# A change to a kernel

A Trainium2 kernel in raw Bass. Each change is traced through the code before it is run; then its result is given, and at the end why.

## The inputs

From the reference program:

~~~python
kernel_name = 'mk_decoder_preln_d2_seqx_r8_c6e62e'
~~~

The reference program's inputs, by name, type and shape:

~~~text
x: float32 [32, 128, 128]
ctx_1024: float32 [32, 128, 128]
L0_attn_w_q: float32 [128, 128]
L0_attn_w_k: float32 [128, 128]
L0_attn_w_v: float32 [128, 128]
L0_attn_w_o: float32 [128, 128]
L0_attn_rel_bias_table: float32 [32, 16]
L0_xattn_Wq: float32 [1024, 128]
L0_xattn_bq: float32 [1024]
L0_xattn_Wk: float32 [1024, 128]
L0_xattn_bk: float32 [1024]
L0_xattn_Wv: float32 [1024, 128]
L0_xattn_bv: float32 [1024]
L0_xattn_Wo: float32 [128, 1024]
L0_xattn_bo: float32 [128]
L0_ffn_Wg: float32 [128, 8]
L0_ffn_bg: float32 [8]
L0_ffn_W1: float32 [8, 128, 512]
L0_ffn_b1: float32 [8, 512]
L0_ffn_W2: float32 [8, 512, 128]
L0_ffn_b2: float32 [8, 128]
L0_ffn_gamma: float32 [128]
L0_ffn_beta: float32 [128]
L1_attn_w_q: float32 [1024, 128]
L1_attn_w_kv: float32 [128, 128]
L1_attn_w_out: float32 [128, 1024]
L1_attn_ln_g: float32 [128]
L1_attn_ln_b: float32 [128]
L1_attn_lno_g: float32 [128]
L1_attn_lno_b: float32 [128]
L1_xattn_Wq: float32 [128, 128]
L1_xattn_bq: float32 [128]
L1_xattn_Wk: float32 [128, 128]
L1_xattn_bk: float32 [128]
L1_xattn_Wv: float32 [128, 128]
L1_xattn_bv: float32 [128]
L1_xattn_Wo: float32 [128, 128]
L1_xattn_bo: float32 [128]
L1_ffn_expert_sel: float32 [64, 128]
L1_ffn_keys: float32 [64, 128, 128]
L1_ffn_values: float32 [64, 128, 128]
~~~

## The kernel

This version passes the check below. Parts that the changes do not touch are left out, as marked.

~~~python
from collections import namedtuple
from contextlib import ExitStack, contextmanager
import numpy as np
import concourse.bass as bass
from concourse import mybir
# ... lines 6 to 11 stand in the diff
ACT = mybir.ActivationFunctionType
AX_X = mybir.AxisListType.X
P = 128
NSEQ = 32
H = 16
DH = P // H
HG = 4
NG = H // HG
REP = 4
VW = 32
HID = 1024
HC = HID // P
EPS = 1e-5
# ... lines 25 to 28 left out
        self.sem = [nc.alloc_semaphore(f"{phase_name}_{name}_{s}") for s in range(slots)]
        self.per_turn, self.credit = per_turn, credit
    def at(self, turn, item=0):
        return turn * self.per_turn + (item + 1 + self.credit)
@contextmanager
def phase(nc):
    before = nc.snapshot_sems()
# ... lines 36 to 47 left out
def open_stages(eng, *opened):
    for stage in opened:
        for s in stage.sem:
            eng.sem_inc(s, stage.credit)
class Steps:
    def __init__(self, eng, sem, turn=0, per_turn=0):
        self.eng, self.sem, self.turn, self.per_turn, self.n, self.base = eng, sem, turn, per_turn, 0, 0
# ... lines 55 to 58 left out
    def after(self, n=None):
# ... lines 60 to 71 left out
    for engine, stage, length, follows in tasks:
# ... lines 73 to 75 left out
        at = first = max([0] + [end[f] for f in follows])
# ... lines 77 to 99 left out
def run(eng, order, turns, stages, steps=None, per_turn=0):
    def call(name, s, i, group):
        stages[name](s, i) if group is None else stages[name](s, i, group)
    for name, s, late, group in order:
        if not late:
            call(name, s, 0, group)
    with eng.Fori(1, turns) as i:
        if steps:
            steps.enter(i - 1, per_turn)
        for name, s, late, group in order:
            call(name, s, i - 1 if late else i, group)
    if steps:
        steps.leave(turns - 1)
    for name, s, late, group in order:
        if late:
            call(name, s, turns - 1, group)
def norm_stats(dve, steps, gate, x, stat, mom, done):
    steps.mark(dve.bn_stats(stat, x))
    steps.after()
    dve.sem_inc(gate, 1)
    steps.mark(dve.bn_aggr(mom, stat))
    steps.after()
    dve.tensor_scalar(mom[:, 1:2], mom[:, 1:2], EPS, None, ALU.add).then_inc(done, 1)
# ... lines 123 to 125 left out
def layer0_attention(nc, a, xres, scratch):
    SL = 4
    TURNS = NSEQ // SL
    PERIOD = 14.5
    LATENCY = 0.3
    with phase(nc) as ctx:
        def sb(name, shape, dt=F32):
            return ctx.enter_context(nc.sbuf_tensor(name, shape, dt))
        def sem(name):
            return nc.alloc_semaphore(name)
# ... lines 136 to 153 left out
        rstd = sb("rstd", [P, SL])
        xn, xt = sb("xn", [P, SL, P]), sb("xt", [P, SL, P])
# ... lines 156 to 158 left out
        nmx, eh = sb("nmx", [P, SL, H]), sb("eh", [P, SL, H * P])
        pt = sb("pt", [P, SL, H * P])
        rcp = sb("rcp", [P, SL, H])
        ao, aot = sb("ao", [P, SL, P]), sb("aot", [P, SL, P])
        cx, ct = sb("cx", [P, SL, P]), sb("ct", [P, SL, P])
        gk, vo, ex = sb("gk", [P, SL, P]), sb("vo", [P, SL, P]), sb("ex", [P, SL, P])
# ... lines 165 to 170 left out
        consts, consts_g, act_consts = sem("consts"), sem("consts_g"), sem("act_consts")
        vsteps, vgate, tgate = sem("vsteps"), sem("vgate"), sem("tgate")
        ctx_in = Stage(nc, "a0", "ctx_in", SL)
        t = stages(nc, "a0", SL, (
            "var", "rstd", "xn", "xt_ps", "xt", "v_ps", "v", "qk",
            "o_ps", "o", "ot_ps", "ao", "aot_ps", "aot", "x1_ps", "x1",
            "c_ps", "c", "g_ps", "g", "s_ps", "vo_ps", "e", "vo", "x2_ps", "colmax"), ("sh_ps", "nmx", "eh", "pt_ps", "pt"), ("qk_ps", "high"))
        def normed(n, before):
            return [("dve", ("norm", n), 0.75, before), ("pool", ("power", n), 0.5, [("dve", ("norm", n))]),
                    ("dve", ("centre", n), 0.3, [("pool", ("power", n))]),
                    ("pe", ("turn", n), 0.25, [("dve", ("centre", n))]),
                    ("act", ("turned", n), 0.2, [("pe", ("turn", n))])]
        order = timetable(
# ... lines 184 to 189 left out
            [task for g in range(NG) for task in (
                ("pe", ("scores", g), 0.7, [("dve", "split")] if g == 0 else [("act", "value")] if g == 1 else
                 [("act", ("exps", g - 2))]),
                ("dve", ("row_max", g), 0.65, [("pe", ("scores", g))]),
                ("act", ("exps", g), 1.1, [("dve", ("row_max", g))]))] +
            [task for g in range(NG) for task in (
                ("pe", ("turn_weights", g), 0.5,
                 [("act", ("exps", g)), ("act", ("exps", g + 2) if g < 2 else ("weights", g - 2))]),
                ("act", ("weights", g), 0.5, [("pe", ("turn_weights", g))]))] +
            [("pe", ("weigh", g), 0.45, [("act", ("weights", NG - 1))]) for g in range(NG)] +
            [("act", "heads", 0.5, [("pe", ("weigh", g)) for g in range(NG)]),
             ("pe", "turn_heads", 0.5, [("act", "heads")]),
             ("dve", "divide", 0.55, [("pe", "turn_heads")]),
             ("pe", "turn_out", 0.25, [("dve", "divide")]),
# ... lines 204 to 219 left out
        def _(sp):
# ... lines 221 to 239 left out
            open_stages(sp, ctx_in)
            with sp.Fori(0, TURNS) as i:
# ... lines 242 to 245 left out
        def _(pool):
            pool.memset(neghalf[:, :], -0.5).then_inc(consts_g, 1)
            pool.memset(ones[:, :], 1.0).then_inc(consts_g, 1)
            pool.memset(va[:, :, :, DH + 1:VW], 0.0).then_inc(consts_g, 1)
            pool.memset(va[:, :, :, DH:DH + 1], 1.0).then_inc(consts_g, 1)
            pool.wait_ge(consts_g, 4)
            open_stages(pool, t.rstd)
            def power(s, i, n):
                pool.wait_ge(t.var.sem[s], i * 2 + (n + 2))
                pool.tensor_tensor(rstd[:, s:s + 1], mom[:, s, 1:2], neghalf[:, :],
                                   ALU.pow).then_inc(t.rstd.sem[s], 1)
            run(pool, order["pool"], TURNS, {"power": power})
        @block.vector
        def _(dve):
            open_stages(dve, t.var, t.xn, t.qk, t.nmx, t.colmax, t.ao, t.vo, t.x1)
            dve.wait_ge(w_in, 16 * 18)
            dve.tensor_scalar(wq[:, :], wq[:, :], DH ** -0.5, None, ALU.mult).then_inc(consts, 1)
# ... lines 263 to 268 left out
            sc = 64 ** -0.5
            dve.wait_ge(fold_ps, 1)
            dve.wait_ge(consts_g, 4)
            dve.tensor_scalar(wqk[:, :], bank[1][0][:, 0:P], sc, None, ALU.mult).then_inc(fold_ready, 1)
            dve.tensor_scalar(ucol[:, :], bank[1][0][:, P:P + 1], sc, None, ALU.mult).then_inc(fold_ready, 1)
            dve.tensor_scalar(wr[:, :], ones[:, :], bank[1][0][:, P + 1:P + 2], sc, ALU.mult,
                              ALU.mult).then_inc(fold_ready, 1)
            dve.tensor_scalar(crow[:, :], ones[0:1, :], bank[1][1][0:1, P:P + 1], sc, ALU.mult,
                              ALU.mult).then_inc(fold_ready, 1)
# ... lines 278 to 281 left out
            def norm(s, i, n):
                if n:
                    dve.wait_ge(t.x1.sem[s], t.x1.at(i))
                dve.sem_inc(vgate, 1)
                steps.mark(dve.bn_stats(stat[:, s, :], xres[:, i * SL + s, :]))
                steps.after()
                dve.sem_inc(vgate, 1)
                steps.mark(dve.bn_aggr(mom[:, s, :], stat[:, s, :]))
                steps.after()
                dve.tensor_scalar(mom[:, s, 1:2], mom[:, s, 1:2], EPS, None,
                                  ALU.add).then_inc(t.var.sem[s], 1)
            def centre(s, i, n):
                dve.wait_ge(t.rstd.sem[s], i * 2 + (n + 2))
                dve.sem_inc(vgate, 1)
                dve.tensor_scalar(xn[:, s, :], xres[:, i * SL + s, :], mom[:, s, 0:1], rstd[:, s:s + 1],
                                  ALU.subtract, ALU.mult).then_inc(t.xn.sem[s], 1)
            def split(s, i):
                dve.wait_ge(t.high.sem[s], t.high.at(i, 0))
                dve.scalar_tensor_tensor(qs[:, s, :], qh[:, s, :], lowq[:, 0:1], bank[s][1][:, :],
                                         ALU.mult, ALU.add)
                dve.wait_ge(t.high.sem[s], t.high.at(i, 1))
                dve.scalar_tensor_tensor(ks[:, s, :], kh[:, s, :], lowk[:, 0:1], bank[s][0][:, :],
                                         ALU.mult, ALU.add).then_inc(t.qk.sem[s], 1)
            def row_max(s, i, g):
                dve.wait_ge(t.sh_ps.sem[s], t.sh_ps.at(i, g))
                dve.tensor_reduce(nmx[:, s, g * HG:(g + 1) * HG],
                                  bank[s][g % 2][:, :].rearrange("p (h k) -> p h k", h=HG),
                                  AX_X, ALU.max, negate=True).then_inc(t.nmx.sem[s], 1)
            def divide(s, i):
# ... lines 311 to 314 left out
                dve.tensor_tensor(ao[:, s, :].rearrange("p (h d) -> p h d", h=H), o[:, :, 0:DH],
                                  rcp[:, s, :].unsqueeze(2).to_broadcast([P, H, DH]),
                                  ALU.mult).then_inc(t.ao.sem[s], 1)
            def add1(s, i):
                dve.wait_ge(t.x1_ps.sem[s], t.x1_ps.at(i))
                dve.sem_inc(vgate, 1)
                dve.tensor_tensor(xres[:, i * SL + s, :], xres[:, i * SL + s, :], bank[s][1][:, 0:P],
                                  ALU.add).then_inc(t.x1.sem[s], 1)
            def col_max(s, i):
                dve.wait_ge(t.s_ps.sem[s], t.s_ps.at(i))
                dve.tensor_reduce(nmax[:, s:s + 1], bank[s][0][:, 0:P], AX_X, ALU.max,
                                  negate=True).then_inc(t.colmax.sem[s], 1)
            def scale_v(s, i):
# ... lines 328 to 331 left out
                dve.tensor_scalar(vo[:, s, :], bank[s][1][:, 0:P], einv[:, s:s + 1], None,
                                  ALU.mult).then_inc(t.vo.sem[s], 1)
            def add2(s, i):
                dve.wait_ge(t.x2_ps.sem[s], t.x2_ps.at(i))
                dve.sem_inc(vgate, 1)
                dve.tensor_tensor(xres[:, i * SL + s, :], xres[:, i * SL + s, :], bank[s][0][:, 0:P], ALU.add)
            run(dve, order["dve"], TURNS, {
                "norm": norm, "centre": centre, "split": split, "row_max": row_max,
                "divide": divide, "add1": add1, "col_max": col_max, "scale_v": scale_v, "add2": add2}, steps, SL * 6)
        @block.scalar
        def _(act):
            open_stages(act, t.xt, t.high, t.v, t.eh, t.pt, t.o, t.aot, t.c, t.g, t.e)
            act.wait_ge(consts_g, 4)
# ... lines 345 to 357 left out
            def exps(s, i, g):
                act.wait_ge(t.nmx.sem[s], t.nmx.at(i, g))
                for h in range(g * HG, (g + 1) * HG):
                    m = act.activation(eh[:, s, h * P:(h + 1) * P], bank[s][g % 2][:, h % HG * P:(h % HG + 1) * P],
                                       ACT.Exp, bias=nmx[:, s, h:h + 1])
# ... lines 363 to 379 left out
            def exp_cols(s, i):
                act.wait_ge(t.colmax.sem[s], t.colmax.at(i))
                act.activation(ex[:, s, :], bank[s][0][:, 0:P], ACT.Exp, bias=nmax[:, s:s + 1],
                               accum_out=esum[:, s:s + 1]).then_inc(t.e.sem[s], 1)
            run(act, order["act"], TURNS, {
                "turned": turned, "high": high, "value": value, "exps": exps, "weights": weights,
                "heads": heads, "out_turned": out_turned, "ctx_turned": ctx_turned, "keys": keys, "exp_cols": exp_cols})
        @block.tensor
        def _(pe):
            open_stages(pe, t.xt_ps, t.qk_ps, t.v_ps, t.sh_ps, t.pt_ps, t.o_ps, t.ot_ps, t.aot_ps,
# ... lines 390 to 409 left out
            pe.wait_ge(consts_g, 4)
            pe.wait_ge(bias_in, 32)
            def turn(s, i, n):
                pe.wait_ge(t.xn.sem[s], i * 2 + (n + 2))
                pe.transpose(bank[s][0][:, 0:P], xn[:, s, :], ident[:, :]).then_inc(t.xt_ps.sem[s], 1)
# ... lines 415 to 425 left out
            def scores(s, i, g):
                if g == 1:
                    pe.wait_ge(t.v.sem[s], t.v.at(i))
                    pe.sem_inc(tgate, 1)
                if g >= 2:
                    pe.wait_ge(t.eh.sem[s], t.eh.at(i, g - 2))
                    pe.sem_inc(tgate, 1)
# ... lines 433 to 465 left out
            def turn_out(s, i):
                pe.wait_ge(t.ao.sem[s], t.ao.at(i))
                pe.transpose(bank[s][0][:, 0:P], ao[:, s, :], ident[:, :]).then_inc(t.aot_ps.sem[s], 1)
# ... lines 469 to 499 left out
def normed_and_turned(nc, ctx, name, xres, xall, number_of_experts):
    TG = 4
    GROUPS = NSEQ // TG
    RING = 4
    PER_BANK = 512 // number_of_experts
    NL = -(-NSEQ // PER_BANK)
    def sb(n, shape, dt=F32):
        return ctx.enter_context(nc.sbuf_tensor(f"{name}_{n}", shape, dt))
    def sem(n):
        return nc.alloc_semaphore(f"{name}_{n}")
    ident, neghalf = sb("ident", [P, P]), sb("neghalf", [P, NSEQ])
    stat, mom, rstd = sb("stat", [P, NSEQ, 6]), sb("mom", [P, NSEQ, 2]), sb("rstd", [P, NSEQ])
    xn, xt = sb("xn", [P, NSEQ, P]), sb("xt", [P, NSEQ, P])
    turned = [ctx.enter_context(nc.psum_tensor(f"{name}_turned{b}", [P, 512], F32)) for b in range(RING)]
    logits = [ctx.enter_context(nc.psum_tensor(f"{name}_logits{b}", [P, 512], F32)) for b in range(NL)]
    w_in, pow_ready, stats_done, aggr_done, var_ready, rstd_ready, xn_ready = (
        sem("w_in"), sem("neghalf_ready"), sem("stats_done"), sem("aggr_done"), sem("var"), sem("rstd_ready"),
# ... lines 517 to 523 left out
    def pool_part(pool):
# ... lines 525 to 527 left out
        pool.tensor_tensor(rstd[:, :], mom[:, :, 1], neghalf[:, :], ALU.pow).then_inc(rstd_ready, 1)
    def dve_part(dve):
# ... lines 530 to 537 left out
        dve.tensor_scalar(mom[:, :, 1], mom[:, :, 1], EPS, None, ALU.add).then_inc(var_ready, 1)
# ... lines 539 to 576 left out
def layer0_routing(nc, a, xres, xall, acc, weight, xs):
    E, TG = 8, 4
    with phase(nc) as ctx:
        def sb(name, shape, dt=F32):
            return ctx.enter_context(nc.sbuf_tensor(f"r0_{name}", shape, dt))
        def sem(name):
            return nc.alloc_semaphore(f"r0_{name}")
# ... lines 584 to 587 left out
        logit, top, idx = sb("logit", [P, NSEQ, E]), sb("top", [P, NSEQ, 8]), sb("idx", [P, NSEQ, 8], U32)
# ... lines 589 to 613 left out
        def _(dve):
# ... lines 615 to 624 left out
            dve.tensor_tensor(gap[:, :], top[:, :, 1], top[:, :, 0], ALU.subtract).then_inc(gap_ready, 1)
# ... lines 626 to 645 left out
            dve.tensor_tensor(weight[:, :, :], weight[:, :, :], second[:, :, :], ALU.add).then_inc(weight_ready, 1)
            for g in range(n.groups):
                dve.wait_ge(bias_ps, g + 1)
                dve.tensor_tensor(n.rows(acc, g), n.rows(n.xn, g), by_bias[g % 2][:, :], ALU.add).then_inc(acc_ready, 1)
# ... lines 650 to 684 left out
def experts(nc, ctx_name, w1_dram, w2_dram, b1_dram, weight, xall, acc, n_experts, chunks, func):
    SL = 2
    TG = 4
    GROUPS = NSEQ // TG
    UP, DOWN = 4, 4
    TURNS = n_experts // SL
    N = SL * GROUPS
    RING, LEAD = (8, 3) if chunks == 1 else (2, 1)
    by_pool = [chunks == 1 and g % 4 != 3 for g in range(N)]
    SPLIT_AT = 2
    with phase(nc) as ctx:
        def sb(name, shape, dt=F32):
            return ctx.enter_context(nc.sbuf_tensor(f"{ctx_name}_{name}", shape, dt))
        def sem(name):
            return nc.alloc_semaphore(f"{ctx_name}_{name}")
# ... lines 700 to 712 left out
        w_high, w_split, pgate = sem("w_high"), sem("w_split"), sem("pgate")
# ... lines 714 to 731 left out
        def _(sp):
            sp.sem_inc(added, N)
# ... lines 734 to 743 left out
        def _(pool):
            pool.sem_inc(w_split, SL)
            def split_weights(i, s):
                pool.wait_ge(w_in[s], i * 32 + 32)
                pool.wait_ge(added, i * N + (s + 1) * GROUPS)
                pool.sem_inc(pgate, 1)
# ... lines 750 to 765 left out
        def _(pe):
            pe.sem_inc(up_ps, UP)
            pe.sem_inc(down_ps, RING)
# ... lines 769 to 801 left out
        def _(act):
            act.sem_inc(hidden_ready, UP)
            with act.Fori(0, TURNS) as i:
# ... lines 805 to 819 left out
        def _(dve):
            dve.sem_inc(mine_ready, 1)
            def add(i, n):
# ... lines 823 to 828 left out
                for k in range(TG):
                    q = g * TG + k
                    m = dve.scalar_tensor_tensor(acc[:, q, :], down[n % DOWN][:, k * P:(k + 1) * P],
                                                 mine[:, s, q:q + 1], acc[:, q, :], ALU.mult, ALU.add)
                m.then_inc(added, 1)
            def step(i, n, last):
# ... lines 835 to 837 left out
                add(i, n)
# ... lines 839 to 842 left out
def layer1_self_attention(nc, a, xres, acc):
    SL = 4
    TURNS = NSEQ // SL
# ... lines 846 to 849 left out
    with phase(nc) as ctx:
        def sb(name, shape, dt=F32):
            return ctx.enter_context(nc.sbuf_tensor(f"s1_{name}", shape, dt))
        def sem(name):
            return nc.alloc_semaphore(f"s1_{name}")
# ... lines 855 to 862 left out
        stat, mom, rstd = sb("stat", [P, SL, 6]), sb("mom", [P, SL, 2]), sb("rstd", [P, SL])
        y, xn, xt = sb("y", [P, SL, P]), sb("xn", [P, SL, P]), sb("xt", [P, SL, P])
        qt, kt, va = sb("qt", [P, SL, HC, P]), sb("kt", [P, SL, P]), sb("va", [P, SL, D + 1])
        nmx, ex = sb("nmx", [P, SL, H]), sb("ex", [P, SL, H * P])
        pt, rcp = sb("pt", [P, SL, H * P]), sb("rcp", [P, SL, H])
        ao, aot = sb("ao", [P, SL, HID]), sb("aot", [P, SL, HC, P])
        bank = [[ctx.enter_context(nc.psum_tensor(f"s1_bank{s}{b}", [P, 512], F32)) for b in range(2)]
                for s in range(SL)]
        w_in, consts_g, consts, vsteps, vgate, tgate = (
            sem("w_in"), sem("consts_g"), sem("consts"), sem("vsteps"), sem("vgate"), sem("tgate"))
        t = stages(nc, "s1", SL, (
            "var", "rstd", "xn", "xt_ps", "xt", "qa_ps", "qb_ps", "qa", "qb", "kv_ps", "kv",
            "aot_ps", "aota", "aotb", "out_ps", "ffn_added", "x_normed"), ("s_ps", "nmx", "e", "pt_ps", "pt", "o_ps", "ao"))
        NLOADS = 11
        def normed(n, before, use, length):
            return [("dve", ("norm", n), 0.75, before), ("pool", ("power", n), 0.5, [("dve", ("norm", n))]),
                    ("dve", (use, n), length, [("pool", ("power", n))])]
        order = timetable(
# ... lines 881 to 889 left out
            [task for g in range(NG) for task in (
                ("pe", ("scores", g), 1.1, ([("act", "keys_values")] + [("dve", "queries_b")] if g < 2 else
                                            [("act", ("exps", g - 2))])),
                ("dve", ("row_max", g), 0.65, [("pe", ("scores", g))]),
                ("act", ("exps", g), 1.1, [("dve", ("row_max", g))]))] +
            [task for g in range(NG) for task in (
                ("pe", ("turn_weights", g), 0.5,
                 [("act", ("exps", g)), ("act", ("exps", g + 2) if g < 2 else ("weights", g - 2))]),
                ("act", ("weights", g), 0.5, [("pe", ("turn_weights", g))]))] +
            [task for g in range(NG) for task in (
                ("pe", ("weigh", g), 0.9, [("act", ("weights", g + 2))] if g < 2 else [("dve", ("divide", g - 2))]),
                ("dve", ("divide", g), 0.65, [("pe", ("weigh", g))]))] +
            [("pe", "turn_out", 0.95, [("dve", ("divide", NG - 1))]),
# ... lines 903 to 908 left out
        def _(sp):
# ... lines 910 to 914 left out
            for n, src in enumerate((a.L0_ffn_gamma, a.L0_ffn_beta, a.L1_attn_lno_g, a.L1_attn_lno_b)):
                sp.dma_start(rows[:, n, :], src.rearrange("(a d) -> a d", a=1).to_broadcast([P, P])).then_inc(w_in, 16)
        @block.gpsimd
        def _(pool):
            pool.memset(neghalf[:, :], -0.5).then_inc(consts_g, 1)
            pool.memset(va[:, :, D:D + 1], 1.0).then_inc(consts_g, 1)
            pool.wait_ge(consts_g, 2)
            open_stages(pool, t.rstd)
            def power(s, i, n):
                pool.wait_ge(t.var.sem[s], i * NORMS + (n + 2))
                pool.tensor_tensor(rstd[:, s:s + 1], mom[:, s, 1:2], neghalf[:, :],
                                   ALU.pow).then_inc(t.rstd.sem[s], 1)
            run(pool, order["pool"], TURNS, {"power": power})
        @block.vector
        def _(dve):
            open_stages(dve, t.var, t.xn, t.qb, t.nmx, t.ao, t.aotb, t.ffn_added, t.x_normed)
            dve.wait_ge(w_in, 16 * (NLOADS + 1))
            dve.wait_ge(consts_g, 2)
            dve.tensor_copy(identb[:, :], ident[:, :]).then_inc(consts, 1)
            dve.tensor_copy(mask[:, :, :], mask_f[:, :].unsqueeze(1).to_broadcast([P, HG, P])).then_inc(consts, 1)
            dve.tensor_scalar(wq[:, :], wq[:, :], 1.0 / D, None, ALU.mult).then_inc(consts, 1)
            steps = Steps(dve, vsteps)
            def normed_rows(s, i, n):
                return (acc[:, i * SL + s, :], xres[:, i * SL + s, :], xn[:, s, :], bank[s][0][:, 0:P])[n]
            def norm(s, i, n):
# ... lines 940 to 945 left out
                dve.sem_inc(vgate, 1)
                norm_stats(dve, steps, vgate, normed_rows(s, i, n), stat[:, s, :], mom[:, s, :], t.var.sem[s])
            def centred(s, i, n, dst):
                dve.wait_ge(t.rstd.sem[s], i * NORMS + (n + 2))
                dve.sem_inc(vgate, 1)
                return dve.tensor_scalar(dst, normed_rows(s, i, n), mom[:, s, 0:1], rstd[:, s:s + 1],
                                         ALU.subtract, ALU.mult)
            def centre(s, i, n):
                done = t.x_normed if n == 1 else t.xn
                centred(s, i, n, xn[:, s, :]).then_inc(done.sem[s], 1)
            def gain_and_add(s, i, n):
# ... lines 957 to 959 left out
                steps.mark(dve.tensor_tensor(y[:, s, :], y[:, s, :], rows[:, gain, :], ALU.mult))
                steps.after()
                steps.mark(dve.tensor_tensor(y[:, s, :], y[:, s, :], rows[:, gain + 1, :], ALU.add))
                steps.after()
                dve.sem_inc(vgate, 1)
                added = dve.tensor_tensor(x, x, y[:, s, :], ALU.add)
# ... lines 966 to 971 left out
            def row_max(s, i, g):
                dve.wait_ge(t.s_ps.sem[s], t.s_ps.at(i, g))
                dve.tensor_reduce(nmx[:, s, g * HG:(g + 1) * HG],
                                  bank[s][g % 2][:, :].rearrange("p (h k) -> p h k", h=HG),
                                  AX_X, ALU.max, negate=True).then_inc(t.nmx.sem[s], 1)
            def divide(s, i, g):
# ... lines 978 to 981 left out
                dve.tensor_tensor(ao[:, s, g * HG * D:(g + 1) * HG * D].rearrange("p (h d) -> p h d", h=HG),
                                  o[:, :, 0:D], rcp[:, s, g * HG:(g + 1) * HG].unsqueeze(2).to_broadcast([P, HG, D]),
                                  ALU.mult).then_inc(t.ao.sem[s], 1)
# ... lines 985 to 988 left out
            run(dve, order["dve"], TURNS, {
                "norm": norm, "centre": centre, "gain_and_add": gain_and_add, "queries_b": queries_b,
                "row_max": row_max, "divide": divide, "out_b": out_b}, steps, SL * 18)
        @block.scalar
        def _(act):
            open_stages(act, t.xt, t.qa, t.kv, t.e, t.pt, t.aota)
# ... lines 995 to 1007 left out
            def exps(s, i, g):
                act.wait_ge(t.nmx.sem[s], t.nmx.at(i, g))
                for h in range(g * HG, (g + 1) * HG):
                    m = act.activation(ex[:, s, h * P:(h + 1) * P], bank[s][g % 2][:, h % HG * P:(h % HG + 1) * P],
                                       ACT.Exp, bias=nmx[:, s, h:h + 1])
# ... lines 1013 to 1020 left out
            run(act, order["act"], TURNS, {
                "turned": turned, "queries_a": queries_a, "keys_values": keys_values, "exps": exps,
                "weights": weights, "out_a": out_a})
        @block.tensor
        def _(pe):
            open_stages(pe, t.xt_ps, t.qa_ps, t.qb_ps, t.kv_ps, t.s_ps, t.pt_ps, t.o_ps, t.aot_ps,
# ... lines 1027 to 1029 left out
            pe.wait_ge(consts_g, 2)
            def turn(s, i):
                pe.wait_ge(t.xn.sem[s], t.xn.at(i))
                pe.transpose(bank[s][0][:, 0:P], xn[:, s, :], ident[:, :]).then_inc(t.xt_ps.sem[s], 1)
# ... lines 1034 to 1046 left out
            def scores(s, i, g):
# ... lines 1048 to 1052 left out
                pe.sem_inc(tgate, 1)
# ... lines 1054 to 1061 left out
            def turn_weights(s, i, g):
# ... lines 1063 to 1066 left out
                for j in range(HG):
                    h = g * HG + j
                    m = pe.transpose(bank[s][g % 2][:, j * P:(j + 1) * P], ex[:, s, h * P:(h + 1) * P], ident[:, :])
                m.then_inc(t.pt_ps.sem[s], 1)
            def weigh(s, i, g):
                if g < 2:
                    pe.wait_ge(t.pt.sem[s], t.pt.at(i, NG - 2 + g))
                else:
                    pe.wait_ge(t.ao.sem[s], t.ao.at(i, g - 2))
# ... lines 1076 to 1080 left out
            def turn_out(s, i):
                pe.wait_ge(t.ao.sem[s], t.ao.at(i, NG - 1))
                for c in range(HC):
                    m = pe.transpose(bank[s][c // 4][:, c % 4 * P:(c % 4 + 1) * P], ao[:, s, c * P:(c + 1) * P],
# ... lines 1085 to 1092 left out
            run(pe, order["pe"], TURNS, {
                "turn": turn, "queries": queries, "keys_values": keys_values, "scores": scores,
                "turn_weights": turn_weights, "weigh": weigh, "turn_out": turn_out,
                "project_out": project_out})
def layer1_cross_attention(nc, a, xres):
    SL = 4
    TURNS = NSEQ // SL
    PERIOD = 19.0
    LATENCY = 0.35
    KEEP = P // 10
    NBIAS = 2 * P
    COPIES = {"qh": (0, 1), "ql": (2, 3), "kh": (0, 2), "kl": (1, 3)}
    with phase(nc) as ctx:
        def sb(name, shape, dt=F32):
            return ctx.enter_context(nc.sbuf_tensor(f"c1_{name}", shape, dt))
        def sem(name):
            return nc.alloc_semaphore(f"c1_{name}")
# ... lines 1110 to 1113 left out
        left1, left2 = sb("left1", [1, NBIAS]), sb("left2", [1, NBIAS])
        bias = sb("bias", [3, NBIAS], BF16)
        onesb = sb("onesb", [3, P], BF16)
        ident, neghalf = sb("ident", [P, P]), sb("neghalf", [P, 1])
        stat, mom, rstd = sb("stat", [P, SL, 6]), sb("mom", [P, SL, 2]), sb("rstd", [P, SL])
        xn, xt = sb("xn", [P, SL, P]), sb("xt", [P, SL, P])
        cx, ct = sb("cx", [P, SL, P]), sb("ct", [P, SL, P])
        qh, kh = sb("qh", [P, SL, P], F16), sb("kh", [P, SL, P], F16)
        ql, kl = sb("ql", [P, SL, P], F16), sb("kl", [P, SL, P], F16)
        qs, ks = sb("qs", [P, SL, 4 * P], F16), sb("ks", [P, SL, 4 * P], F16)
        va, ot = sb("va", [P, SL, H, VW]), sb("ot", [P, SL, NG * P])
        sc = sb("sc", [P, SL, H * P])
        rest = sb("rest", [P, SL, HG, P])
# ... lines 1127 to 1133 stand in the diff
        picks = sem("picks")
        w_in, consts_g, parts_ready, bias_in, vsteps, vgate, tgate = (
            sem("w_in"), sem("consts_g"), sem("parts"), sem("bias_in"), sem("vsteps"), sem("vgate"), sem("tgate"))
        ctx_in = Stage(nc, "c1", "ctx_in", SL)
        t = stages(nc, "c1", SL, (
            "var", "rstd", "xn", "xt_ps", "xt", "c_ps", "c", "q_ps", "k_ps", "qs_ps", "ks_ps", "v_ps", "qh", "kh", "low", "v", "qk",
            "o_ps", "o", "ot_ps", "ao", "aot_ps", "aot", "x_ps"), ("s_ps", "s", "top8", "nmx", "rest", "next8", "over", "e", "kept", "pt_ps", "pt"))
        order = timetable(
            [("dve", "norm", 0.75, []),
             ("pool", "power", 0.50, [("dve", "norm")]),
             ("dve", "centre", 0.30, [("pool", "power")]),
             ("pe", "turn", 0.40, [("dve", "centre")]),
             ("act", "turned", 0.40, [("pe", "turn")]),
             ("pe", "project", 1.00, [("act", "turned")]),
             ("act", "high", 0.60, [("pe", "project")]),
             ("dve", "low", 0.70, [("act", "high")]),
             ("pe", "spread", 1.70, [("dve", "low")]),
             ("act", "spread", 1.20, [("pe", "spread")]),
             ("pe", "value", 0.40, [("act", "spread")]),
# ... lines 1153 to 1164 stand in the diff
                ("act", ("weights", g), 0.50, [("pe", ("turn_weights", g))]))] +
            [("pe", ("weigh", g), 0.45, [("act", ("weights", NG - 1))]) for g in range(NG)] +
            [("act", "heads", 0.6, [("pe", ("weigh", g)) for g in range(NG)]),
             ("pe", "turn_heads", 0.5, [("act", "heads")]),
             ("dve", "divide", 0.55, [("pe", "turn_heads")]),
             ("pe", "turn_out", 0.25, [("dve", "divide")]),
             ("act", "out_turned", 0.25, [("pe", "turn_out")]),
             ("pe", "project_out", 0.40, [("act", "out_turned")]),
             ("dve", "add", 0.25, [("pe", "project_out")])], PERIOD, LATENCY, SL)
        block = ctx.enter_context(nc.Block())
        @block.sync
        def _(sp):
            for dst, src in ((wv, a.c1_wv), (wo, a.c1_wo), (brow, a.c1_bias[:, 8 * P:10 * P]), (ident, a.ident)):
# ... lines 1178 to 1182 left out
                                 ).then_inc(w_in, 16)
            for dst, src in ((bq, a.L1_xattn_bq), (bk, a.L1_xattn_bk)):
                sp.dma_start(dst[:, :], src.rearrange("(p a) -> p a", a=1)).then_inc(w_in, 16)
            sp.wait_ge(parts_ready, 6)
            sp.dma_start(bias[:, :], parts[:, :, :]).then_inc(bias_in, 16)
            open_stages(sp, ctx_in)
            with sp.Fori(0, TURNS) as i:
                for s in range(SL):
                    sp.wait_ge(t.c_ps.sem[s], t.c_ps.at(i, -1))
                    sp.dma_start(cx[:, s, :], a.ctx_1024[i * SL + s]).then_inc(ctx_in.sem[s], 16)
        @block.gpsimd
        def _(pool):
            pool.memset(neghalf[:, :], -0.5).then_inc(consts_g, 1)
# ... lines 1196 to 1216 stand in the diff
            dve.tensor_scalar(wq[:, :], wq[:, :], DH ** -0.5, None, ALU.mult)
            dve.tensor_scalar(bq[:, :], bq[:, :], DH ** -0.5, None, ALU.mult).then_inc(parts_ready, 1)
            dve.wait_ge(parts_ready, 1)
            dve.wait_ge(picks, len(COPIES))
            for part, copies in COPIES.items():
                for copy in copies:
                    dve.tensor_copy(pick[part][:, :, :, copy, :],
                                    ident[:, :].rearrange("p (g j d) -> p j g d", g=NG, j=HG)).then_inc(picks, 1)
            dve.tensor_copy(parts[:, 0, :], brow[:, :]).then_inc(parts_ready, 1)
            dve.wait_ge(parts_ready, 2)
            dve.tensor_tensor(left1[:, :], brow[:, :], parts[:, 0, :], ALU.subtract).then_inc(parts_ready, 1)
            dve.wait_ge(parts_ready, 3)
            dve.tensor_copy(parts[:, 1, :], left1[:, :]).then_inc(parts_ready, 1)
# ... lines 1230 to 1234 left out
            def norm(s, i):
                dve.sem_inc(vgate, 1)
                norm_stats(dve, steps, vgate, xres[:, i * SL + s, :], stat[:, s, :], mom[:, s, :], t.var.sem[s])
            def centre(s, i):
                dve.wait_ge(t.rstd.sem[s], t.rstd.at(i))
                dve.sem_inc(vgate, 1)
                dve.tensor_scalar(xn[:, s, :], xres[:, i * SL + s, :], mom[:, s, 0:1], rstd[:, s:s + 1],
                                  ALU.subtract, ALU.mult).then_inc(t.xn.sem[s], 1)
            def low(s, i):
                dve.wait_ge(t.qh.sem[s], t.qh.at(i))
                dve.scalar_tensor_tensor(ql[:, s, :], bank[s][1][:, 0:P], bq[:, 0:1], qh[:, s, :], ALU.add, ALU.subtract)
                dve.wait_ge(t.kh.sem[s], t.kh.at(i))
                dve.scalar_tensor_tensor(kl[:, s, :], bank[s][0][:, 0:P], bk[:, 0:1], kh[:, s, :], ALU.add, ALU.subtract
                                         ).then_inc(t.low.sem[s], 1)
            def top8(s, i, g):
                dve.wait_ge(t.s.sem[s], t.s.at(i, g))
                dve.sem_inc(vgate, 1)
                for h in range(g * HG, (g + 1) * HG):
                    m = dve.max(top[:, s, h, :], sc[:, s, h * P:(h + 1) * P])
# ... lines 1254 to 1261 stand in the diff
            def next8(s, i, g):
                dve.wait_ge(t.rest.sem[s], t.rest.at(i, g))
                dve.sem_inc(vgate, 1)
# ... lines 1265 to 1276 stand in the diff
                steps.mark(dve.reciprocal(rcp[:, s, :], o[:, :, DH]))
                steps.after()
                dve.tensor_tensor(ao[:, s, :].rearrange("p (h d) -> p h d", h=H), o[:, :, 0:DH],
                                  rcp[:, s, :].unsqueeze(2).to_broadcast([P, H, DH]),
                                  ALU.mult).then_inc(t.ao.sem[s], 1)
            def add(s, i):
                dve.wait_ge(t.x_ps.sem[s], t.x_ps.at(i))
                dve.sem_inc(vgate, 1)
# ... lines 1285 to 1291 stand in the diff
            act.wait_ge(consts_g, 4)
            act.wait_ge(w_in, 16 * 14)
            act.wait_ge(parts_ready, 1)
            def turned(s, i):
                act.wait_ge(t.c_ps.sem[s], t.c_ps.at(i))
                act.copy(ct[:, s, :], bank[s][1][:, 0:P]).then_inc(t.c.sem[s], 1)
                act.wait_ge(t.xt_ps.sem[s], t.xt_ps.at(i))
                act.copy(xt[:, s, :], bank[s][0][:, 0:P]).then_inc(t.xt.sem[s], 1)
            def high(s, i):
                act.wait_ge(t.q_ps.sem[s], t.q_ps.at(i))
                act.activation(qh[:, s, :], bank[s][1][:, 0:P], ACT.Identity, bias=bq[:, 0:1]).then_inc(t.qh.sem[s], 1)
                act.wait_ge(t.k_ps.sem[s], t.k_ps.at(i))
                act.activation(kh[:, s, :], bank[s][0][:, 0:P], ACT.Identity, bias=bk[:, 0:1]).then_inc(t.kh.sem[s], 1)
# ... lines 1305 to 1313 left out
            def scores(s, i, g):
                act.wait_ge(t.s_ps.sem[s], t.s_ps.at(i, g))
                act.copy(sc[:, s, g * 512:(g + 1) * 512], bank[s][g % 2][:, :]).then_inc(t.s.sem[s], 1)
            def exps(s, i, g):
                act.wait_ge(t.kept.sem[s], t.kept.at(i, g - 1))
                act.wait_ge(t.nmx.sem[s], t.nmx.at(i, g))
                for h in range(g * HG, (g + 1) * HG):
                    m = act.activation(ex[:, s, h % HG * P:(h % HG + 1) * P], sc[:, s, h * P:(h + 1) * P],
                                       ACT.Exp, bias=nmx[:, s, h:h + 1])
# ... lines 1323 to 1332 left out
            run(act, order["act"], TURNS, {
                "turned": turned, "high": high, "spread": spread, "value": value, "scores": scores, "exps": exps,
                "weights": weights, "heads": heads, "out_turned": out_turned})
        @block.tensor
        def _(pe):
            open_stages(pe, t.xt_ps, t.c_ps, t.q_ps, t.k_ps, t.qs_ps, t.ks_ps, t.v_ps, t.s_ps, t.pt_ps, t.o_ps, t.ot_ps, t.aot_ps, t.x_ps)
            pe.wait_ge(w_in, 16 * 14)
            pe.wait_ge(parts_ready, 6)
            pe.wait_ge(picks, 3 * len(COPIES))
            pe.wait_ge(bias_in, 16)
            pe.wait_ge(consts_g, 4)
            def add_row(out, first):
                pe.matmul(out, onesb[:, :], bias[:, first:first + P], start=True, stop=False)
            def turn(s, i):
                pe.wait_ge(t.xn.sem[s], t.xn.at(i))
                pe.wait_ge(ctx_in.sem[s], i * 16 + 17)
                pe.transpose(bank[s][1][:, 0:P], cx[:, s, :], ident[:, :]).then_inc(t.c_ps.sem[s], 1)
                pe.transpose(bank[s][0][:, 0:P], xn[:, s, :], ident[:, :]).then_inc(t.xt_ps.sem[s], 1)
# ... lines 1351 to 1355 left out
            def spread(s, i):
                pe.wait_ge(t.low.sem[s], t.low.at(i))
# ... lines 1358 to 1364 left out
            def value(s, i):
                pe.wait_ge(t.qk.sem[s], t.qk.at(i))
                pe.sem_inc(tgate, 1)
# ... lines 1368 to 1370 left out
            def scores(s, i, g):
# ... lines 1372 to 1377 left out
                pe.sem_inc(tgate, 1)
# ... lines 1379 to 1383 left out
            def turn_weights(s, i, g):
# ... lines 1385 to 1388 left out
                pe.wait_ge(t.kept.sem[s], t.kept.at(i, g))
                for j in range(HG):
                    h = g * HG + j
                    m = pe.transpose(bank[s][g % 2][:, j * P:(j + 1) * P], sc[:, s, h * P:(h + 1) * P], ident[:, :])
# ... lines 1393 to 1407 left out
            def turn_out(s, i):
                pe.wait_ge(t.ao.sem[s], t.ao.at(i))
                pe.transpose(bank[s][0][:, 0:P], ao[:, s, :], ident[:, :]).then_inc(t.aot_ps.sem[s], 1)
            def project_out(s, i):
                pe.wait_ge(t.aot.sem[s], t.aot.at(i))
                pe.sem_inc(tgate, 1)
# ... lines 1414 to 1416 left out
            run(pe, order["pe"], TURNS, {
                "turn": turn, "project": project, "spread": spread, "value": value, "scores": scores, "turn_weights": turn_weights,
                "weigh": weigh, "turn_heads": turn_heads, "turn_out": turn_out, "project_out": project_out})
def layer1_experts(nc, a, xres, xs, ys, out):
    E, KEPT, TG, SB = 64, 4, 4, 8
    BANKS = NSEQ // SB
    TILES = NSEQ * KEPT + E
    GROUPS = TILES // TG
    RING = 6
    TURNS = GROUPS // RING
# ... lines 1427 to 1429 left out
    with phase(nc) as ctx:
        def sb(name, shape, dt=F32):
            return ctx.enter_context(nc.sbuf_tensor(f"e1_{name}", shape, dt))
        def sem(name):
            return nc.alloc_semaphore(f"e1_{name}")
# ... lines 1435 to 1438 left out
        stat, mom, rstd = sb("stat", [P, NSEQ, 6]), sb("mom", [P, NSEQ, 2]), sb("rstd", [P, NSEQ])
        xn, xt = sb("xn", [P, NSEQ, P]), sb("xt", [P, 2, TG * P])
        sel, rest, top = sb("sel", [P, NSEQ, E]), sb("rest", [P, SB, E]), sb("top", [P, NSEQ, 8])
# ... lines 1442 to 1447 left out
        place, kept = sb("place", [P, NSEQ, E]), sb("kept", [P, NSEQ, 8])
# ... lines 1449 to 1459 left out
        w_in, consts_g, consts = sem("w_in"), sem("consts_g"), sem("consts")
        unit_in = [sem(f"unit_in{r}") for r in range(WR)]
        unit_high, unit_low = sem("unit_high"), sem("unit_low")
        vsteps, var_ready, rstd_ready, xn_ready = sem("vsteps"), sem("var"), sem("rstd"), sem("xn")
# ... lines 1464 to 1478 left out
        def flow(eng, first, second, third):
# ... lines 1480 to 1492 left out
            with eng.Fori(0, TURNS - 1) as i:
                turn(i, False)
            turn(TURNS - 1, True)
        @block.sync
        def _(sp):
# ... lines 1498 to 1505 left out
            for r in range(RING):
                sp.sem_inc(y_out[r], 16)
# ... lines 1508 to 1523 left out
            with sp.Fori(0, TURNS - 1) as i:
                turn(i, False)
            turn(TURNS - 1, True)
# ... lines 1527 to 1532 left out
        def _(pool):
            pool.memset(neghalf[:, :], -0.5).then_inc(consts_g, 1)
            pool.memset(ones[:, :], 1.0).then_inc(consts_g, 1)
            pool.wait_ge(consts_g, 2)
            def power(b):
                pool.wait_ge(var_ready, b + 1)
                pool.tensor_tensor(rstd[:, b * SB:(b + 1) * SB], mom[:, b * SB:(b + 1) * SB, 1],
                                   neghalf[:, 0:SB], ALU.pow).then_inc(rstd_ready, 1)
            def low(u):
# ... lines 1542 to 1545 left out
            power(0)
            power(1)
            for u in range(0, 3):
                low(u)
            power(2)
            for u in range(3, 8):
                low(u)
            power(3)
            for u in range(8, UNITS):
                low(u)
            for b in range(BANKS):
                pool.wait_ge(address_ready, b + 1)
                for q in range(b * SB, (b + 1) * SB):
                    for k in range(KEPT):
                        pool.indirect_dma_start(xs, bass.IndirectOffsetOnAxis(ap=address[:, q, k:k + 1], axis=0),
                                                xn[:, q, :], None).then_inc(scattered, 16)
            for r in range(RING):
                pool.wait_ge(y_out[r], 16 * (TURNS + 1))
# ... lines 1564 to 1571 left out
        def _(dve):
            steps = Steps(dve, vsteps)
            def stats(b):
# ... lines 1575 to 1582 left out
                dve.tensor_scalar(mom[:, b * SB:(b + 1) * SB, 1], mom[:, b * SB:(b + 1) * SB, 1], EPS, None,
                                  ALU.add).then_inc(var_ready, 1)
            def centre(b):
                dve.wait_ge(rstd_ready, b + 1)
                for q in range(b * SB, (b + 1) * SB):
                    m = dve.tensor_scalar(xn[:, q, :], xres[:, q, :], mom[:, q, 0:1], rstd[:, q:q + 1],
                                          ALU.subtract, ALU.mult)
                m.then_inc(xn_ready, 1)
            def choose(b):
                seqs = range(b * SB, (b + 1) * SB)
                dve.wait_ge(sel_ready, b + 1)
                for q in seqs:
                    m = dve.max(top[:, q, :], sel[:, q, :])
                steps.mark(m)
                steps.after()
                steps.mark(dve.tensor_scalar(top[:, b * SB:(b + 1) * SB, KEPT:8], top[:, b * SB:(b + 1) * SB, KEPT:8],
                                             0.0, -1.0, ALU.mult, ALU.add))
                steps.after()
                for q in seqs:
                    m = dve.match_replace(rest[:, q % SB, :], top[:, q, :], sel[:, q, :], -1.0)
                steps.mark(m)
                steps.after()
                dve.tensor_scalar(mine[:, b * SB:(b + 1) * SB, :], rest[:, :, :], 0.0, None,
                                  ALU.is_lt).then_inc(mine_ready, 1)
                dve.wait_ge(mine_ready, b + 1)
                steps.mark(dve.tensor_reduce(in_bank[:, :], mine[:, b * SB:(b + 1) * SB, :].rearrange("p s e -> p e s"),
                                             AX_X, ALU.add))
                steps.after()
                dve.tensor_tensor(earlier[:, b + 1, :], earlier[:, b, :], in_bank[:, :], ALU.add
# ... lines 1612 to 1615 left out
            dve.tensor_scalar(edges[:, :], number[:, 0:NSEQ], float(P), None, ALU.mult).then_inc(consts, 1)
            for k in range(TILES // E):
                dve.tensor_scalar(tile_no[:, k * E:(k + 1) * E], number[0:E, :], float(k * E), None,
                                  ALU.add).then_inc(consts, 1)
            dve.memset(earlier[:, 0, :], 0.0).then_inc(earlier_ready, 1)
            dve.wait_ge(consts, 2 + TILES // E)
            dve.tensor_tensor(upto_me[:, :], before_me[:, :], ident[:, :], ALU.add).then_inc(consts, 1)
# ... lines 1623 to 1636 left out
            dve.wait_ge(consts_g, 2)
# ... lines 1638 to 1641 left out
            steps.mark(dve.tensor_reduce(tiles[:, :], filled[:, :], AX_X, ALU.add))
            steps.after()
            dve.tensor_scalar(slots_row[:, :], ones[0:E, :], tiles[:, 0:1], float(P), ALU.mult,
                              ALU.mult).then_inc(tiles_ready, 1)
            dve.tensor_scalar(tiles_row[:, :], ones[0:E, :], tiles[:, 0:1], None, ALU.mult).then_inc(tiles_ready, 1)
            def addresses(b):
                part = slice(b * SB, (b + 1) * SB)
                dve.wait_ge(place_ps, b + 1)
                steps.mark(dve.scalar_tensor_tensor(
                    place[:, part, :].rearrange("p s e -> p (s e)"), logits[b][:, :], 1.0,
                    mine[:, part, :].rearrange("p s e -> p (s e)"), ALU.add, ALU.mult))
                steps.after()
                for q in range(b * SB, (b + 1) * SB):
                    m = dve.max(kept[:, q, :], place[:, q, :])
                steps.mark(m)
                steps.after()
                steps.mark(dve.tensor_scalar(slot[:, :, :], kept[:, part, 0:KEPT], -1.0, None, ALU.add))
# ... lines 1659 to 1674 left out
            dve.tensor_scalar(past[:, :], tile_no[:, :], last_tile[:, 0:1], None, ALU.is_ge).then_inc(past_ready, 1)
# ... lines 1676 to 1678 left out
            dve.tensor_scalar(whose[:, :], counts[0:1, 64:64 + TILES], float(E - 1), float(4 * P), ALU.min,
                              ALU.mult).then_inc(whose_ready, 1)
# ... lines 1681 to 1690 left out
            dve.sem_inc(xl_ready, 2)
            dve.sem_inc(hl_ready, 2)
            dve.sem_inc(y_ready[0], 2)
# ... lines 1694 to 1710 left out
            dve.sem_inc(combined, CR)
# ... lines 1712 to 1723 left out
        def _(act):
# ... lines 1725 to 1744 left out
            act.sem_inc(xh_ready, 2)
            act.sem_inc(hh_ready, 2)
            act.sem_inc(y_ready[1], 2)
# ... lines 1748 to 1763 left out
        def _(pe):
            pe.sem_inc(rows_ps, RING)
            pe.sem_inc(up_ps, XR)
            pe.sem_inc(down_ps, XR)
# ... lines 1768 to 1792 left out
            for b in range(BANKS):
# ... lines 1794 to 1797 left out
                if b == 1:
                    pe.wait_ge(consts, 6)
                    pe.wait_ge(consts_g, 2)
# ... lines 1801 to 1936 left out
~~~

## The check

Each version is built for the chip and then run in the instruction-level simulator with its race detector on. The run must end, and the outputs must be finite and agree with the reference within bounds. A version can fail by a data race, a semaphore race, a deadlock, NaN or inf, wrong values, a read of memory that it has not written, or a refusal by the build. The simulator fills memory that was never written with NaN and refuses most reads of bytes that still belong to an earlier tile.

## Change 1, to the kernel above

~~~diff
--- before.py
+++ after.py
@@ -6,6 +6,7 @@
 F32 = mybir.dt.float32
 F16 = mybir.dt.float16
 BF16 = mybir.dt.bfloat16
+U8 = mybir.dt.uint8
 U32 = mybir.dt.uint32
 I32 = mybir.dt.int32
 ALU = mybir.AluOpType
@@ -1127,7 +1128,7 @@
         top, next_ = sb("top", [P, SL, H, 8]), sb("next", [P, SL, H, 8])
         nmx = sb("nmx", [P, SL, H])
         ex, pt = sb("ex", [P, SL, HG * P]), sb("pt", [P, SL, H * P])
-        over = sb("over", [P, SL, HG, P], BF16)
+        over, minus = sb("over", [P, SL, HG, P], BF16), sb("minus", [P, 1])
         rcp, ao, aot = sb("rcp", [P, SL, H]), sb("ao", [P, SL, P]), sb("aot", [P, SL, P])
         bank = [[ctx.enter_context(nc.psum_tensor(f"c1_bank{s}{b}", [P, 512], F32)) for b in range(2)]
                 for s in range(SL)]
@@ -1153,12 +1154,13 @@
              ("act", "value", 0.20, [("pe", "value")])] +
             score_tasks("scores", 0.5, "act", "scores", 0.5, [("act", "spread")], [("act", "value")]) +
             [task for g in range(NG) for task in (
-                ("dve", ("top8", g), 0.85, [("act", ("scores", g))]),
-                ("dve", ("rest", g), 0.95, [("dve", ("top8", g))] + ([("dve", ("next8", g - 1))] if g else [])),
-                ("act", ("exps", g), 1.15, [("dve", ("rest", g))] + ([("pool", ("keep", g - 1))] if g else [])),
-                ("dve", ("next8", g), 0.85, [("dve", ("rest", g))]),
-                ("dve", ("above", g), 0.75, [("dve", ("next8", g))] + ([("pool", ("keep", g - 1))] if g else [])),
-                ("pool", ("keep", g), 1.25, [("dve", ("above", g)), ("act", ("exps", g))]))] +
+                ("dve", ("top8", g), 1.10, [("act", ("scores", g))]),
+                ("pool", ("negate", g), 0.30, [("dve", ("top8", g))]),
+                ("dve", ("rest", g), 1.40, [("dve", ("top8", g))] + ([("dve", ("next8", g - 1))] if g else [])),
+                ("act", ("exps", g), 1.55, [("pool", ("negate", g))] + ([("pool", ("keep", g - 1))] if g else [])),
+                ("dve", ("next8", g), 1.10, [("dve", ("rest", g))]),
+                ("pool", ("above", g), 1.20, [("dve", ("next8", g))] + ([("pool", ("keep", g - 1))] if g else [])),
+                ("pool", ("keep", g), 1.20, [("pool", ("above", g)), ("act", ("exps", g))]))] +
             [task for g in range(NG) for task in (
                 ("pe", ("turn_weights", g), 0.85,
                  [("pool", ("keep", g)), ("act", ("scores", NG - 1))] + ([("act", ("weights", g - 2))] if g > 1 else [])),
@@ -1196,21 +1198,33 @@
             pool.memset(va[:, :, :, DH + 1:VW], 0.0).then_inc(consts_g, 1)
             pool.memset(va[:, :, :, DH:DH + 1], 1.0).then_inc(consts_g, 1)
             pool.memset(onesb[:, :], 1.0).then_inc(consts_g, 1)
-            pool.wait_ge(consts_g, 4)
-            open_stages(pool, t.rstd)
+            pool.memset(minus[:, :], -1.0).then_inc(consts_g, 1)
+            pool.wait_ge(consts_g, 5)
+            open_stages(pool, t.rstd, t.nmx, t.over, t.kept)
             def power(s, i):
                 pool.wait_ge(t.var.sem[s], t.var.at(i))
                 pool.tensor_tensor(rstd[:, s:s + 1], mom[:, s, 1:2], neghalf[:, :],
                                    ALU.pow).then_inc(t.rstd.sem[s], 1)
+            def negate(s, i, g):
+                pool.wait_ge(t.top8.sem[s], t.top8.at(i, g))
+                pool.tensor_tensor(nmx[:, s, g * HG:(g + 1) * HG], top[:, s, g * HG:(g + 1) * HG, 0],
+                                   minus[:, :].to_broadcast([P, HG]), ALU.mult).then_inc(t.nmx.sem[s], 1)
+            def above(s, i, g):
+                pool.wait_ge(t.next8.sem[s], t.next8.at(i, g))
+                for j in range(HG):
+                    h = g * HG + j
+                    m = pool.scalar_tensor_tensor(over[:, s, j, :], sc[:, s, h * P:(h + 1) * P], next_[:, s, h, KEEP - 9:KEEP - 8], ex[:, s, j*P:j*P+P],
+                                           ALU.is_ge, ALU.mult)
+                m.then_inc(t.over.sem[s], 1)
             def keep(s, i, g):
                 pool.wait_ge(t.over.sem[s], t.over.at(i, g))
                 pool.wait_ge(t.e.sem[s], t.e.at(i, g))
                 pool.tensor_tensor(sc[:, s, g * 512:(g + 1) * 512].rearrange("p (h k) -> p h k", h=HG), over[:, s, :, :],
                                    ex[:, s, :].rearrange("p (h k) -> p h k", h=HG), ALU.mult).then_inc(t.kept.sem[s], 1)
-            run(pool, order["pool"], TURNS, {"power": power, "keep": keep})
+            run(pool, order["pool"], TURNS, {"power": power, "negate": negate, "above": above, "keep": keep})
         @block.vector
         def _(dve):
-            open_stages(dve, t.var, t.xn, t.low, t.top8, t.nmx, t.rest, t.next8, t.over, t.kept, t.ao)
+            open_stages(dve, t.var, t.xn, t.low, t.top8, t.rest, t.next8, t.ao)
             dve.wait_ge(w_in, 16 * 14)
             for part in COPIES:
                 dve.memset(pick[part][:, :, :, :, :], 0.0).then_inc(picks, 1)
@@ -1254,8 +1268,7 @@
                 m.then_inc(t.top8.sem[s], 1)
             def rest_of_scores(s, i, g):
                 dve.wait_ge(t.top8.sem[s], t.top8.at(i, g))
-                dve.tensor_scalar(nmx[:, s, g * HG:(g + 1) * HG], top[:, s, g * HG:(g + 1) * HG, 0], -1.0, None,
-                                  ALU.mult).then_inc(t.nmx.sem[s], 1)
+                dve.wait_ge(t.next8.sem[s], t.next8.at(i, g - 1))
                 for h in range(g * HG, (g + 1) * HG):
                     m = dve.match_replace(rest[:, s, h % HG, :], top[:, s, h, :], sc[:, s, h * P:(h + 1) * P], -3.0e38)
                 m.then_inc(t.rest.sem[s], 1)
@@ -1265,12 +1278,6 @@
                 for h in range(g * HG, (g + 1) * HG):
                     m = dve.max(next_[:, s, h, :], rest[:, s, h % HG, :])
                 m.then_inc(t.next8.sem[s], 1)
-            def above(s, i, g):
-                dve.wait_ge(t.next8.sem[s], t.next8.at(i, g))
-                dve.wait_ge(t.kept.sem[s], t.kept.at(i, g - 1))
-                dve.tensor_tensor(over[:, s, :, :], sc[:, s, g * 512:(g + 1) * 512].rearrange("p (h k) -> p h k", h=HG),
-                                  next_[:, s, g * HG:(g + 1) * HG, KEEP - 9:KEEP - 8].to_broadcast([P, HG, P]),
-                                  ALU.is_ge).then_inc(t.over.sem[s], 1)
             def divide(s, i):
                 dve.wait_ge(t.ot_ps.sem[s], t.ot_ps.at(i))
                 o = bank[s][0][:, :].rearrange("p (h d) -> p h d", h=H)
@@ -1285,7 +1292,7 @@
                 dve.tensor_tensor(xres[:, i * SL + s, :], xres[:, i * SL + s, :], bank[s][1][:, 0:P], ALU.add)
             run(dve, order["dve"], TURNS, {
                 "norm": norm, "centre": centre, "low": low, "top8": top8, "rest": rest_of_scores,
-                "next8": next8, "above": above, "divide": divide, "add": add}, steps, SL * 3)
+                "next8": next8, "divide": divide, "add": add}, steps, SL * 3)
         @block.scalar
         def _(act):
             open_stages(act, t.xt, t.c, t.qh, t.kh, t.qk, t.v, t.s, t.e, t.pt, t.o, t.aot)
~~~

### Trace

1. The diff, in order.
 - A constant `U8` is added; no printed line uses it.
 - `minus`, a [P, 1] F32 SBUF tensor, is added beside `over`.
 - The timetable: `top8`, `rest` and `next8` stay on dve with new lengths. `negate` is new on pool. `above` moves from dve to pool. `exps` now follows `negate`.
 - Pool set-up: a fifth memset, `wait_ge(consts_g, 5)`, and `open_stages` of `rstd`, `nmx`, `over`, `kept`.
 - Pool gains `negate` (reads `top` and `minus`, writes `nmx`) and `above` (reads `sc`, `next_` and `ex`, writes `over`).
 - Dve opens fewer stages. `rest_of_scores` loses the `nmx` instruction and gains a wait on `next8`. Dve `above` goes, with its waits on `next8` and `kept`.

2. Set-up. `minus` is written by `pool.memset(minus[:, :], -1.0).then_inc(consts_g, 1)`, and pool waits for 5 before any `negate`. The waits of `act` and `pe` remain `consts_g >= 4`. Can four increments then come from a set that lacks a needed memset? The five memsets are on one engine. `pe` uses ones such as `onesb`; the suspicion is that the count 4 could be met by a set that includes `minus`. All eight cores must signal for an instruction to complete, and each core takes the instructions in its queue order, so the fifth completes after the fourth on every core. That closes the suspicion for strict FIFO cores; it is at most a lesser doubt.

3. Space: `minus` has 4 bytes a partition, so growth is negligible.

4. Credits. `open_stages` moves `nmx`, `over` and `kept` to pool, which is now the engine that increments each of them. `at(turn, item)` is `turn * per_turn + item + 1 + credit`. These stages are in the tuple of four-item names, so with four groups `at(0, 0)` is 1 + credit, `at(0, 3)` is 4 + credit, a middle trip `at(4, 0)` is 17 + credit, and the last `at(7, 3)` is 32 + credit. Each of `negate`, `above` and `keep` increments once per group, so 4 per turn and 32 per slot in 8 turns. The counts agree.

5. `negate`. It waits `t.top8.at(i, g)`, whose increment sits on the fourth `dve.max` of the group. It reads `top[:, s, g * HG:(g + 1) * HG, 0]`, shape [P, 4], against `minus` broadcast to [P, 4]; output `nmx` is [P, 4]. All are SBUF, which GpSimd may reach. `exps` still waits `t.nmx.at(i, g)`. Could next turn's `top8` overwrite `top` under a running `negate`? `top8` waits `t.s`, which `act` raises after its previous-turn `exps` has passed the `nmx` wait. That chain closes it.

6. `rest_of_scores`. It now waits `t.next8.at(i, g - 1)` before overwriting `rest`. For g = 0, i = 0 this is `at(0, -1)` = credit, met by the opening. For g = 1 it needs 1 + credit, given by `next8(0)`, which the timetable places before `rest(1)` through `("dve", ("next8", g - 1))`. At i = 7, g = 3 it needs 31 + credit. No cycle forms.

7. The operands of the new pool instruction: `over[:, s, j, :]` is [P, 128] BF16, `sc` is [P, 128], the scalar is `next_[:, s, h, 3:4]` (KEEP is 12), a [P, 1] column, and `ex[:, s, j*P:j*P+P]` is [P, 128]. Shapes agree and all lie in SBUF. Is `scalar_tensor_tensor` legal on GpSimd? The Trainium skill does not say. The kernel's printed pool arithmetic uses `tensor_tensor`, even for multiplying by a constant in `negate`, which leaves a real doubt about the build but settles nothing.

8. Who writes `ex` before `above` reads it? `exps` on `act` writes `ex[:, s, h % HG * P:(h % HG + 1) * P]`. `above` has one wait: `pool.wait_ge(t.next8.sem[s], t.next8.at(i, g))`. Take s = 0, i = 0, g = 0. The chain into it is `scores` → `top8(0)` → `rest(0)` → `next8(0)`, on act then dve only. `exps(0)` hangs off `negate(0)` by `nmx`. Both branches start at `top8(0)` and meet only in `keep`, which waits `t.over` and `t.e`. Does any line carry `e(0)` into `above(0)`? Pool's order gives `negate(0)` before `above(0)`, but completion of `negate` only allows `exps` to start. The wait `t.e.at(i, g)` is in `keep`, which the timetable puts after `above`. None does.

9. Could another wait order them the other way? `exps(0)` waits `t.kept.at(0, -1)`, which is the opening credit, and `nmx`; neither follows `above(0)`. For g = 1, `exps(1)` waits `kept(0)`, and `above(1)` follows `keep(0)` on pool; again `above(1)` does not wait on `e(1)`, and `exps(1)` does not wait on `above(1)`. At i = 4, g = 2 and at i = 7, g = 3 the same pair is open. So `act` writes `ex` and pool reads the same bytes with no order, in every group. The timetable's entry for `above` lists only `next8` and `keep(g - 1)`; a planned time is not a wait anyway. The Trainium skill's architecture page says engines run in parallel and synchronise only by semaphores, so this is a race on SBUF.

10. On the first trip, `ex` may also hold no `exps` result at all when `above(0)` runs, which would be a read of memory that it has not written on some schedules. The race is the more general form of the same fault.

11. Values, if order happened to be right. `above` makes `over = (sc >= next_) * ex`. `keep` then multiplies `over` by `ex` again, so the kept weight is the square of the exponential. The row's normaliser comes from the same weights through `va`'s ones column, so the attention would be finite but sharpened: wrong values as well.

12. The removed wait on `kept(g - 1)` in the old `above`. It guarded `over` against the earlier `keep` read. Now `keep(g - 1)` and `above(g)` are on the same pool, and each core handles its own 16 partitions in order, so no core writes what another reads. `next_` and `sc` reads in `above` follow `next8`, and `keep` writes `sc` only after `over` and `e`. The `next_` and `sc` accesses close; for `over` no wait on `kept` is left in `above` and the order rests on one engine's queue, a lesser doubt.

13. Weighing. The unordered read of `ex` by `above` against `exps` holds in every group and slot, and the race detector meets it before any output is compared. The squared weights would be a second fault. A refusal of the pool instruction by the build would come earlier, but nothing printed establishes it. The forecast is a data race on `ex`.

Verdict before the run: it fails with a data race (chance of passing: 3 in 100).

### Result

The version was refused by the build.

~~~text
ValueError: I-8867: Engine Pool is invalid for TensorScalarPtr instruction. Must be DVE. A scalar_tensor_tensor runs only on the Vector engine (DVE), and the compiler refuses the program. Use nc.vector.scalar_tensor_tensor
  line 1224, in _: run(pool, order["pool"], TURNS, {"power": power, "negate": negate, "above": above, "keep": keep})
  line 106, in run: call(name, s, 0, group)
  line 103, in call: stages[name](s, i) if group is None else stages[name](s, i, group)
  line 1216, in above: m = pool.scalar_tensor_tensor(over[:, s, j, :], sc[:, s, h * P:(h + 1) * P], next_[:, s, h, KEEP - 9:KEEP - 8], ex[:, s, j*P:j*P+P],
~~~

## Why change 1 failed

Another version passed the same check. Against the failing version (the hunks that bear on the fault; 4 others are left out):

~~~diff
--- before.py
+++ after.py
@@ -1211,10 +1210,11 @@
                                    minus[:, :].to_broadcast([P, HG]), ALU.mult).then_inc(t.nmx.sem[s], 1)
             def above(s, i, g):
                 pool.wait_ge(t.next8.sem[s], t.next8.at(i, g))
-                for j in range(HG):
-                    h = g * HG + j
-                    m = pool.scalar_tensor_tensor(over[:, s, j, :], sc[:, s, h * P:(h + 1) * P], next_[:, s, h, KEEP - 9:KEEP - 8], ex[:, s, j*P:j*P+P],
-                                           ALU.is_ge, ALU.mult)
+                pool.wait_ge(t.kept.sem[s], t.kept.at(i, g - 1))
+                pool.sem_inc(pgate, 1)
+                for h in range(g * HG, (g + 1) * HG):
+                    m = pool.tensor_scalar(over[:, s, h % HG, :], sc[:, s, h * P:(h + 1) * P],
+                                           next_[:, s, h, KEEP - 9:KEEP - 8], None, ALU.is_ge)
                 m.then_inc(t.over.sem[s], 1)
             def keep(s, i, g):
                 pool.wait_ge(t.over.sem[s], t.over.at(i, g))
~~~

The build stops at the instruction that change 1 adds inside `above` on GpSimd: `m = pool.scalar_tensor_tensor(over[:, s, j, :], ..., ex[:, s, j*P:j*P+P], ALU.is_ge, ALU.mult)`. The message gives the rule: "Engine Pool is invalid for TensorScalarPtr instruction. Must be DVE", and a `scalar_tensor_tensor` "runs only on the Vector engine (DVE)". The call stack runs through `run` at `call(name, s, 0, group)`, the prologue, so the first `above` traced is enough and no synchronisation is examined. The rule comes from the message.

The repair replaces the call by `pool.tensor_scalar(over[:, s, h % HG, :], sc[...], next_[...], None, ALU.is_ge)`. That is a cure: the refused instruction is gone, and the passing build accepts this form with its [P, 1] scalar. The same edit drops the `ex` operand, so the read of `ex` with no wait on `t.e` and the second multiplication by `ex` vanish too. The other kernel lines that call `scalar_tensor_tensor`, such as `split` and `low`, are issued on `dve`, which is what the rule asks.

On a chip. The build refuses this version, so no program exists and nothing reaches a chip.

The trace in hindsight. Step 7 asked the deciding question, "Is `scalar_tensor_tensor` legal on GpSimd?", and left it as a doubt that "settles nothing". Step 13 then ranked it below the race because "nothing printed establishes it". The message's rule was indeed not printed, but the pattern was: every printed `scalar_tensor_tensor` is on `dve`, and printed pool arithmetic is `tensor_tensor` only. A refusal would precede any race, so the doubt deserved more weight.

Step 9's race and step 11's squared weights follow from the printed lines, but neither was run. The passing version has neither, since its `above` does not read `ex`.

Step 2 argued completion order from each core's FIFO; the GPSIMD page says that a core starts its share of the next instruction after finishing its own. It also says an increment belongs to completion on all eight cores, so the conclusion stands only as an inference. Step 12 treated the removed `kept` wait in the same way; the repair restores `pool.wait_ge(t.kept.sem[s], t.kept.at(i, g - 1))`. Whether its absence alone would fail was not run.

To carry over. When a change moves an operation from the Vector engine to GpSimd and also changes the instruction, settle first whether that instruction may be built on GpSimd, since a refusal comes before any race. A form that the kernel uses only on `dve` is a warning.
